# A change to a kernel

A Trainium2 kernel in raw Bass. Each change is traced through the code before it is run; then its result is given, and at the end why.

## The inputs

From the reference program:

~~~python
kernel_name = 'mk_vit_tower_d2_tok_img256_r4_98cb6f'
~~~

The reference program's inputs, by name, type and shape:

~~~text
x: float32 [64, 1, 128, 128]
L0_tok_W: float32 [7, 64]
L0_tok_b: float32 [64]
L0_attn_Wq: float32 [64, 64]
L0_attn_Wk: float32 [64, 64]
L0_attn_Wv: float32 [64, 64]
L0_attn_Wo: float32 [64, 64]
L0_ffn_ln1_w: float32 [64]
L0_ffn_ln2_w: float32 [64]
L0_ffn_wq: float32 [64, 64]
L0_ffn_wk: float32 [32, 64]
L0_ffn_wv: float32 [32, 64]
L0_ffn_wo: float32 [64, 64]
L0_ffn_router_w: float32 [8, 64]
L0_ffn_w1: float32 [8, 170, 64]
L0_ffn_w2: float32 [8, 64, 170]
L0_ffn_w3: float32 [8, 170, 64]
L1_attn_Wq: float32 [64, 256]
L1_attn_Wkv: float32 [64, 512]
L1_attn_Wout: float32 [256, 64]
L1_attn_bout: float32 [64]
L1_attn_Wg: float32 [64, 256]
L1_attn_bg: float32 [256]
L1_attn_lq1: float32 [16]
L1_attn_lk1: float32 [16]
L1_attn_lq2: float32 [16]
L1_attn_lk2: float32 [16]
L1_attn_ln_gamma: float32 [32]
L1_attn_ln_beta: float32 [32]
L1_ffn_router_w: float32 [8, 64]
L1_ffn_w1: float32 [8, 682, 64]
L1_ffn_w2: float32 [8, 64, 682]
L1_ffn_w3: float32 [8, 682, 64]
~~~

## The kernel

This version passes the check below. Parts that the changes do not touch are left out, as marked.

~~~python
import math
import numpy as np
import concourse.bass as bass
from concourse import mybir
from contextlib import ExitStack
B = 64
IMG = 128
SIDE = 8
L = SIDE * SIDE
C = 64
P = 128
NTOK = B * L
NT = NTOK // P
# ... lines 14 to 19 left out
NE = 8
# ... lines 21 to 23 left out
DV = 32
# ... lines 25 to 28 left out
ETOK = 256
NET = 40
RW_ = C + 2
assert NET % 8 == 0 and NET * ETOK >= 2 * NTOK + (NE - 1) * ETOK
MAPS = [(0, 0), (1, 0), (0, 1), (1, 1), (3, 2), (2, 3), (3, 3)]
def constants():
# ... lines 35 to 49 left out
    def add(name, a):
        full = np.zeros((P, a.shape[1]), np.float32)
# ... lines 52 to 89 left out
def build(nc, d, out, cols):
    F32, F16, I32, U32 = mybir.dt.float32, mybir.dt.float16, mybir.dt.int32, mybir.dt.uint32
    ALU, ACT, AX = mybir.AluOpType, mybir.ActivationFunctionType, mybir.AxisListType
    with ExitStack() as top:
        def tile(ctx, name, shape, dt=F32):
            return ctx.enter_context(nc.sbuf_tensor(name, shape, dt))
        phase_sems = []
        def sem(ctx, name):
            s = ctx.enter_context(nc.semaphore(name))
            if ctx is not top:
                phase_sems.append(s)
            return s
        def phase_block(ctx):
            def clear():
                for s in phase_sems:
                    nc.gpsimd.sem_clear(s)
                phase_sems.clear()
                nc.all_engine_barrier()
            ctx.callback(clear)
            return ctx.enter_context(nc.Block())
        def bc(ap, dims):
            return ap.unsqueeze(2).broadcast_to(list(ap.shape) + [dims])
        def over(ap, n):
            return ap.unsqueeze(1).broadcast_to([ap.shape[0], n, ap.shape[1]])
        PS = top.enter_context(nc.psum_tensor("PS", [P, 8, 512], F32))
        H = tile(top, "H", [P, NT, C])
        KC = tile(top, "KC", [P, sum(b - a for a, b in [cols[k] for k in cols])])
        def k(name, rows=P):
            a, b = cols[name]
            return KC[0:rows, a:b]
        ident = k("ident")
# ... lines 121 to 138 left out
        consts_ok = sem(top, "consts_ok")
        with ExitStack() as ctx:
# ... lines 141 to 158 left out
            img_in = [sem(ctx, f"img_in{i}") for i in range(B // NIM)]
            consts_in, weights_in = sem(ctx, "consts_in"), sem(ctx, "weights_in")
            prep_mm, prep_done, w_step = sem(ctx, "prep_mm"), sem(ctx, "prep_done"), sem(ctx, "w_step")
            lam_exp = sem(ctx, "lam_exp")
            rows_mm, rows_copied = sem(ctx, "rows_mm"), sem(ctx, "rows_copied")
            cols_mm, cols_copied = sem(ctx, "cols_mm"), sem(ctx, "cols_copied")
            tok_mm, tok_ready, tok_out, tok_in = (sem(ctx, n) for n in ("tok_mm", "tok_ready", "tok_out", "tok_in"))
            wd_ready = sem(ctx, "wd_ready")
# ... lines 167 to 169 left out
            def _(sp):
                sp.dma_start(KC[:], d["consts"]).then_inc(consts_in, 16)
                sp.dma_start(WT[:], d["L0_tok_W"]).then_inc(consts_in, 16)
                for i in range(B // NIM):
                    sp.dma_start(IM[:, i * NIM:(i + 1) * NIM, :],
                                 d["x"][i * NIM:(i + 1) * NIM].rearrange("b r c -> r b c")).then_inc(img_in[i], 16)
                tok_rows = tok_dram.rearrange("(t p x) c -> t p (x c)", p=P, x=SIDE)
                for t in range(NG // 2):
                    sp.wait_ge(tok_ready, t + 1)
                    sp.dma_start(tok_rows[t], HT[:, t, :]).then_inc(tok_out, 16)
                sp.wait_ge(tok_out, 16 * (NG // 2))
                sp.dma_start(H[:], tok_dram.rearrange("(t p) c -> p t c", p=P)).then_inc(tok_in, 16)
                sp.wait_ge(tok_in, 16)
            @block.scalar
            def _(act):
                for dst, name in ((RAW[:, 0, :], "L0_attn_Wq"), (RAW[:, 1, :], "L0_attn_Wk"), (RAW[:, 2, :], "L0_attn_Wv"),
                                  (RAW[:, 3, :], "L0_attn_WoT"), (RAW[:, 4, :], "L0_ffn_wq"), (WKR[:], "L0_ffn_wk"),
                                  (WV0R[:], "L0_ffn_wvT"), (WO0[:], "L0_ffn_woT"), (WQKVG[:], "L1_qkvg"), (BG[:], "L1_bg"),
                                  (WOUT[:], "L1_out"), (RW[:], "router"), (LNW[:], "ln_w"), (BTOK[:], "tok_b"),
                                  (BOUT[:], "bout"), (LNH[:], "ln_head"), (LQ[:], "lam_q")):
                    act.dma_start(dst, d[name]).then_inc(weights_in, 16)
                act.wait_ge(w_step, 3)
                nc.scalar.activation(LE[:], LS[:], ACT.Exp).then_inc(lam_exp, 1)
                for i in range(B // 16):
                    act.wait_ge(rows_mm, i + 1)
                    nc.scalar.activation(A1[:, i * 16:(i + 1) * 16, :].rearrange("p b o -> p (b o)"),
                                         PS[:, i % 4, :], ACT.Copy).then_inc(rows_copied, 1)
                    act.wait_ge(cols_mm, i + 1)
                    nc.scalar.activation(A2[:, :, i * P:(i + 1) * P].rearrange("p o (b y) -> p b o y", b=16),
                                         PS[0:32, 4 + i % 2, :].rearrange("p (b o y) -> p b o y", o=NOP, y=SIDE),
                                         ACT.Copy).then_inc(cols_copied, 1)
# ... lines 201 to 266 left out
                nc.vector.tensor_scalar(WK2[:], PS[0:C, 6, 256:384], LNW[:, 0:1], None, ALU.mult)
                nc.vector.tensor_scalar(WV0[:], WV0R[:], LNW[:, 0:1], None, ALU.mult).then_inc(prep_done, 1)
                for t in range(NG // 2):
                    dve.wait_ge(tok_mm, t + 1)
                    nc.vector.tensor_tensor(HT[:, t, :].rearrange("p (x c) -> p x c", x=SIDE),
                                            PS[:, t, :].rearrange("p (x c) -> p x c", x=SIDE),
                                            over(BTOK[:], SIDE), ALU.add).then_inc(tok_ready, 1)
        X2 = tile(top, "X2", [P, NT, C])
# ... lines 275 to 282 stand in the diff
            for what, n in zip(waits[0::2], counts):
                eng.wait_ge(what, n)
        class Norm:
            def __init__(self, ctx, name):
                self.total, self.ssq, self.var, self.rstd = (
                    tile(ctx, f"{name}_{f}", [P, STREAMS, GT]) for f in ("total", "ssq", "var", "rstd"))
                self.cen, self.sq, self.z = (tile(ctx, f"{name}_{f}", [P, STREAMS, GT, C]) for f in ("cen", "sq", "z"))
                self.total_ok, self.cen_ok, self.sq_ok, self.ssq_ok, self.var_ok, self.rstd_ok, self.z_ok = (
                    sem(ctx, f"{name}_{f}_ok") for f in ("total", "cen", "sq", "ssq", "var", "rstd", "z"))
# ... lines 292 to 307 left out
            def scale(self, dve, s, n):
                dve.wait_ge(self.rstd_ok, n)
                nc.vector.tensor_tensor(self.z[:, s], self.cen[:, s], bc(self.rstd[:, s], C), ALU.mult).then_inc(self.z_ok, 1)
        def tiles(a, g):
            return a[:, bass.ds(g * GT, GT), :]
        with ExitStack() as ctx:
# ... lines 314 to 318 left out
            filled, lnb_in = sem(ctx, "b_filled"), sem(ctx, "b_lnb_in")
            zT_mm, zT_ok, u_mm, u_ok, v_mm, v_ok, sc_mm, att_ok, ctx_mm, h_ok = (
                sem(ctx, "b_" + n) for n in ("zT_mm", "zT_ok", "u_mm", "u_ok", "v_mm", "v_ok", "sc_mm", "att_ok", "ctx_mm", "h_ok"))
            block = phase_block(ctx)
            @block.sync
            def _(sp):
                sp.dma_start(LNB[:], d["ln_rows"]).then_inc(lnb_in, 16)
                for rows in XD:
                    sp.dma_start(rows, d["empty"]).then_inc(filled, 16)
                sp.wait_ge(lnb_in, 16)
                sp.wait_ge(filled, 16 * len(XD))
            @block.vector
            def _(dve):
                with dve.Fori(0, NG // STREAMS) as it:
# ... lines 333 to 348 left out
                    for s, n in enumerate(ns):
                        dve.wait_ge(ctx_mm, n)
                        nc.vector.tensor_tensor(hs[s], hs[s], PS[:, 4 * s, 0:GT * C].rearrange("p (t c) -> p t c", c=C),
                                                ALU.add).then_inc(h_ok, 1)
            @block.scalar
            def _(act):
                with act.Fori(0, NG // STREAMS) as it:
                    ns = [it * STREAMS + s + 1 for s in range(STREAMS)]
                    for s, n in enumerate(ns):
                        ln.square(act, s, n)
                    for s, n in enumerate(ns):
                        act.wait_ge(zT_mm, n)
                        nc.scalar.activation(zT[:, s], PS[0:C, 4 * s, :], ACT.Copy).then_inc(zT_ok, 1)
                    for s, n in enumerate(ns):
                        act.wait_ge(u_mm, n)
                        nc.scalar.activation(uT[:, s], PS[0:C, 4 * s + 1, :], ACT.Copy).then_inc(u_ok, 1)
            @block.gpsimd
            def _(pool):
                with pool.Fori(0, NG // STREAMS) as it:
                    for s in range(STREAMS):
                        ln.power(pool, s, it * STREAMS + s + 1)
# ... lines 370 to 398 left out
        with ExitStack() as ctx:
# ... lines 400 to 418 left out
            (vz_ok, rq_ok, rr_ok, nz_ok, nT_mm, nT_ok, q_mm, k_mm, v_mm, q_ok, k_ok, kr_mm, kb_ok, vb_ok, sc_mm, sm_ok, mx_ok,
             sub_ok, exp_ok, eT_mm, eT_ok, av_mm, rs_ok, y_ok, yT_mm, yT_ok, o_mm, x2_ok, h_ok, init) = (sem(ctx, "c_" + n) for n in names)
# ... lines 421 to 478 left out
            def _(act):
                with act.Fori(0, NG // STREAMS) as it:
# ... lines 481 to 495 left out
                    for s, n in enumerate(ns):
                        act.wait_ge(eT_mm, n)
                        nc.scalar.activation(eT[:, s].rearrange("p t k l -> p (t k l)"),
                                             PS[:, 4 * s + 1:4 * s + 3, :].rearrange("p k n -> p (k n)"), ACT.Copy).then_inc(eT_ok, 1)
                    for s, n in enumerate(ns):
                        act.wait_ge(yT_mm, n)
                        nc.scalar.activation(yT[:, s], PS[0:C, 4 * s + 3, :], ACT.Copy).then_inc(yT_ok, 1)
            @block.gpsimd
            def _(pool):
                nc.gpsimd.memset(vb[:], 0.0).then_inc(init, 1)
                pool.wait_ge(init, 1)
                for h in range(2):
                    nc.gpsimd.memset(vb[h * L:(h + 1) * L, :, :, :, h, HD:HD + 1], 1.0).then_inc(init, 1)
                    pool.wait_ge(init, h + 2)
                with pool.Fori(0, NG // STREAMS) as it:
                    ns = [it * STREAMS + s + 1 for s in range(STREAMS)]
                    for s, n in enumerate(ns):
                        ln.power(pool, s, n)
                    for s, n in enumerate(ns):
                        pool.wait_ge(rq_ok, n)
                        nc.gpsimd.tensor_tensor(rr[:, s], rq[:, s], NHALF[:, 0:GT], ALU.pow).then_inc(rr_ok, 1)
# ... lines 517 to 576 left out
        def features(layer):
            src = X2 if layer == 0 else H
            with ExitStack() as ctx:
                nm = f"f{layer}"
# ... lines 581 to 583 left out
                zw_ok, row_ok, fT_mm, fT_ok, lg_mm, lg_ok = (
                    sem(ctx, f"{nm}_{n}") for n in ("zw_ok", "row_ok", "fT_mm", "fT_ok", "lg_mm", "lg_ok"))
                block = phase_block(ctx)
                @block.vector
                def _(dve):
                    with dve.Fori(0, NG // STREAMS) as it:
# ... lines 590 to 598 left out
                        for s, n in enumerate(ns):
                            ln.scale(dve, s, n)
                            dve.wait_ge(ln.z_ok, n)
                            nc.vector.tensor_tensor(zw[:, s], ln.z[:, s], over(LNB[:, layer, :], GT), ALU.mult).then_inc(zw_ok, 1)
                        for s, n in enumerate(ns):
                            dve.wait_ge(lg_mm, n)
                            nc.vector.tensor_copy(tiles(LG, gs[s]), PS[:, 4 * s + 1, 0:GT * NE].rearrange("p (t e) -> p t e", e=NE)).then_inc(lg_ok, 1)
                @block.scalar
                def _(act):
                    with act.Fori(0, NG // STREAMS) as it:
                        ns = [it * STREAMS + s + 1 for s in range(STREAMS)]
                        for s, n in enumerate(ns):
                            ln.square(act, s, n)
                        for s, n in enumerate(ns):
                            act.wait_ge(fT_mm, n)
                            nc.scalar.activation(fT[:, s], PS[0:C, 4 * s, :], ACT.Copy).then_inc(fT_ok, 1)
                            for c in range(2):
                                last = nc.scalar.activation(ROW[:, c, bass.ds((it * STREAMS + s) * GT, GT), 0:C], zw[:, s], ACT.Copy)
                            last.then_inc(row_ok, 1)
                @block.gpsimd
                def _(pool):
                    with pool.Fori(0, NG // STREAMS) as it:
                        for s in range(STREAMS):
                            ln.power(pool, s, it * STREAMS + s + 1)
                @block.tensor
                def _(pe):
                    with pe.Fori(0, NG // STREAMS) as it:
                        ns = [it * STREAMS + s + 1 for s in range(STREAMS)]
                        for s, n in enumerate(ns):
                            wait_apart(pe, zw_ok, n)
                            for t in range(GT):
                                last = nc.tensor.transpose(PS[0:C, 4 * s, t * P:(t + 1) * P], zw[:, s, t, :], ident)
                            last.then_inc(fT_mm, 1)
                        for s, n in enumerate(ns):
                            pe.wait_ge(fT_ok, n)
                            for t in range(GT):
                                last = nc.tensor.matmul(PS[:, 4 * s + 1, t * NE:(t + 1) * NE], fT[:, s, t * P:(t + 1) * P],
                                                        RW[:, layer, :], start=True, stop=True)
                            last.then_inc(lg_mm, 1)
        def experts(layer):
            hid = HID0 if layer == 0 else HID1
            full, rest = hid // P, hid % P
            wcols = (2 * full + 1) * P
# ... lines 642 to 648 stand in the diff
                stage = tile(ctx, nm + "_stage", [P, 2, wcols])
                whi = tile(ctx, nm + "_whi", [P, NE * wcols], F16)
                wlo = tile(ctx, nm + "_wlo", [P, NE * wcols], F16)
                w2 = tile(ctx, nm + "_w2", [P, NE * (full + 1) * C])
                xt = tile(ctx, nm + "_xt", [P, UN, 2, RW_])
                xs = tile(ctx, nm + "_xs", [P, UN, ETOK], F16)
                sil = tile(ctx, nm + "_sil", [P, PAIRS, 2 * ETOK])
                hid_t = tile(ctx, nm + "_hid", [P, PAIRS, 2 * ETOK])
                yg = tile(ctx, nm + "_yg", [P, UN, 2, C])
                yid = tile(ctx, nm + "_yid", [P, UN, 2], U32)
                y12 = tile(ctx, nm + "_y12", [P, 2, NT, C])
                rt = [tile(ctx, f"{nm}_rt{n}", [P, NT, NE]) for n in range(10)]
                rv = [tile(ctx, f"{nm}_rv{n}", [P, NT]) for n in range(6)]
                re = [tile(ctx, f"{nm}_re{n}", [P, NE]) for n in range(4)]
                of_tile = tile(ctx, nm + "_of_tile", [P, NET, NE])
                ex_f = tile(ctx, nm + "_ex_f", [P, NET])
# ... lines 665 to 681 stand in the diff
                    sp.dma_start(w2[:].rearrange("p (e n) -> p e n", e=NE), w2d.rearrange("e p j c -> p e (j c)")).then_inc(w2_in, 16)
                    for e in range(NE):
                        if e >= 2:
                            sp.wait_ge(wlo_ok, e - 1)
                        sp.dma_start(stage[:, e % 2, :], w13[e]).then_inc(w_in[e % 2], 16)
                    sp.wait_ge(sent, 16 * 2 * NT)
                    def load(a, n):
                        sp.dma_start(xt[:, a], rows_dram[bass.ds(n * ETOK, ETOK), :].rearrange("(b p) n -> p b n", p=P)).then_inc(x_in[a], 16)
                    for a in range(UN):
                        load(a, a)
                    with sp.Fori(0, NET // UN - 1) as it:
# ... lines 693 to 702 stand in the diff
                    for c in range(2):
                        for t in range(NT):
                            nc.gpsimd.indirect_dma_start(
                                out=rows_dram, out_offset=bass.IndirectOffsetOnAxis(ap=pos[:, c, t:t + 1], axis=0),
                                in_=ROW[:, c, t, :], in_offset=None).then_inc(sent, 16)
                    pool.wait_ge(sent, 16 * 2 * NT)
                    with pool.Fori(0, NET // UN) as it:
                        for a in range(UN):
                            wait_apart(pool, yg_ok, it * UN + a + 2)
                            for b in range(2):
                                nc.gpsimd.indirect_dma_start(
                                    out=out_dram, out_offset=bass.IndirectOffsetOnAxis(ap=yid[:, a, b:b + 1], axis=0),
                                    in_=yg[:, a, b, :], in_offset=None).then_inc(y_out[a], 16)
                            if a >= UN // 2:
                                pool.wait_ge(y_out[a - UN // 2], it * 32 + 32)
                                pool.sem_inc(y_free, 1)
                        for a in range(UN - UN // 2, UN):
                            pool.wait_ge(y_out[a], it * 32 + 32)
                            pool.sem_inc(y_free, 1)
                @block.scalar
                def _(act):
                    act.wait_ge(r_step, 2)
                    nc.scalar.activation(rt[0][:], rt[0][:], ACT.Exp).then_inc(r_exp, 1)
# ... lines 726 to 741 stand in the diff
                    both = rt[5][:].rearrange("p t e -> p (t e)")
                    nc.tensor.matmul(PS[:, 0, 0:NT * NE], k("before"), both, start=True, stop=True)
                    nc.tensor.matmul(PS[:, 1, 0:NT * NE], k("ones"), both, start=True, stop=True).then_inc(counted, 1)
# ... lines 745 to 757 stand in the diff
                                wait_apart(pe, xs_ok, it * UN + a + 1)
                            for v, j in enumerate(units[u]):
                                parts = ((0, j), (1, full + j)) if j < full else ((0, 2 * full),)
                                for bank, col in parts:
                                    o = PS[:, 2 * (q % PAIRS) + bank, v * ETOK:(v + 1) * ETOK]
                                    at = ex[a] * wcols + col * P
                                    nc.tensor.matmul(o, whi[:, bass.ds(at, P)], xs[:, a], start=True, stop=False)
                                    last = nc.tensor.matmul(o, wlo[:, bass.ds(at, P)], xs[:, a], start=False, stop=True)
                            last.then_inc(up_mm, 1)
                        def down(q):
                            a, u = seq[q]
                            pe.wait_ge(hid_ok, it * len(seq) + q + 1)
                            if u == 0:
                                pe.wait_ge(yg_ok, it * UN + a + 1)
                            for v, j in enumerate(units[u]):
# ... lines 773 to 789 stand in the diff
                def _(dve):
                    r_at = [0]
                    def step(ins):
                        r_at[0] += 1
                        ins.then_inc(r_step, 1)
                        dve.wait_ge(r_step, r_at[0])
                    tt, red = nc.vector.tensor_tensor, nc.vector.tensor_reduce
                    prob, prob2, w, one1, both, cum, cum2, one2, full_pos, tmp = rt[0], rt[1], rt[2], rt[3], rt[5], rt[6], rt[7], rt[4], rt[8], rt[9]
# ... lines 798 to 838 left out
                    for c, one in ((0, one1), (1, one2)):
# ... lines 840 to 842 left out
                        step(nc.vector.tensor_copy(ROW[:, c, :, C], k("token")[:, c * NT:(c + 1) * NT]))
                    step(tt(of_tile[:], over(end[:], NET), bc(k("tile_at"), NE), ALU.is_le))
                    step(red(ex_f[:], of_tile[:], op=ALU.add, axis=AX.X))
                    step(nc.vector.tensor_scalar(ex_f[:], ex_f[:], NE - 1.0, None, ALU.min))
                    nc.vector.tensor_copy(ex_i[:], ex_f[:]).then_inc(routed, 1)
                    for e in range(NE):
                        dve.wait_ge(whi_ok, e + 1)
                        nc.vector.scalar_tensor_tensor(out=wlo[:, e * wcols:(e + 1) * wcols], in0=stage[:, e % 2], scalar=WSCALE,
                                                       in1=whi[:, e * wcols:(e + 1) * wcols], op0=ALU.mult, op1=ALU.subtract)\
# ... lines 852 to 871 stand in the diff
                            if j2 < full:
                                last = nc.vector.tensor_tensor(hid_t[:, w], sil[:, w], PS[:, 2 * w + 1, :], ALU.mult)
                            else:
                                nc.vector.tensor_tensor(hid_t[:, w, 0:ETOK], sil[:, w, 0:ETOK], PS[:, 2 * w + 1, 0:ETOK], ALU.mult)
# ... lines 876 to 890 stand in the diff
            NC = 4
            CT = NT // NC
            with ExitStack() as ctx:
                nm = ctx_name
                total, ssq, rstd = (tile(ctx, f"{nm}_{f}", [P, NT]) for f in ("total", "ssq", "rstd"))
                cen, sq = (tile(ctx, f"{nm}_{f}", [P, NT, C]) for f in ("cen", "sq"))
                total_ok, cen_ok, sq_ok, ssq_ok, var_ok, rstd_ok, z_ok, zT_mm, zT_ok = (
                    sem(ctx, f"{nm}_{f}") for f in ("total_ok", "cen_ok", "sq_ok", "ssq_ok", "var_ok", "rstd_ok", "z_ok", "zT_mm", "zT_ok"))
                block = phase_block(ctx)
                part = [slice(c * CT, (c + 1) * CT) for c in range(NC)]
                @block.vector
                def _(dve):
                    for c in range(NC):
                        nc.vector.tensor_reduce(total[:, part[c]], src[:, part[c]], op=ALU.add, axis=AX.X).then_inc(total_ok, 1)
                        dve.wait_ge(total_ok, c + 1)
                        nc.vector.scalar_tensor_tensor(out=cen[:, part[c]], in0=bc(total[:, part[c]], C), scalar=-1.0 / C,
                                                       in1=src[:, part[c]], op0=ALU.mult, op1=ALU.add).then_inc(cen_ok, 1)
                    for c in range(NC):
                        dve.wait_ge(sq_ok, c + 1)
                        nc.vector.tensor_reduce(ssq[:, part[c]], sq[:, part[c]], op=ALU.add, axis=AX.X).then_inc(ssq_ok, 1)
                        dve.wait_ge(ssq_ok, c + 1)
                        nc.vector.tensor_scalar(ssq[:, part[c]], ssq[:, part[c]], 1.0 / C, eps, ALU.mult, ALU.add).then_inc(var_ok, 1)
                    for c in range(NC):
                        dve.wait_ge(rstd_ok, c + 1)
                        nc.vector.tensor_tensor(cen[:, part[c]], cen[:, part[c]], bc(rstd[:, part[c]], C), ALU.mult).then_inc(z_ok, 1)
                    for g in range(NG):
                        dve.wait_ge(zT_ok, g + 1)
                        nc.vector.tensor_tensor(dst[C:P, g * GTOK:(g + 1) * GTOK], PS[0:C, g, :], dst[0:C, g * GTOK:(g + 1) * GTOK], ALU.subtract)
                @block.scalar
                def _(act):
                    for c in range(NC):
                        act.wait_ge(cen_ok, c + 1)
                        nc.scalar.activation(sq[:, part[c]], cen[:, part[c]], ACT.Square).then_inc(sq_ok, 1)
                    for g in range(NG):
                        act.wait_ge(zT_mm, g + 1)
                        nc.scalar.activation(dst[0:C, g * GTOK:(g + 1) * GTOK], PS[0:C, g, :], ACT.Copy).then_inc(zT_ok, 1)
                @block.gpsimd
                def _(pool):
                    for c in range(NC):
                        pool.wait_ge(var_ok, c + 1)
                        nc.gpsimd.tensor_tensor(rstd[:, part[c]], ssq[:, part[c]], NHALF[:, 0:CT], ALU.pow).then_inc(rstd_ok, 1)
                @block.tensor
                def _(pe):
                    for g in range(NG):
                        pe.wait_ge(z_ok, g * GT // CT + 1)
                        for t in range(GT):
                            last = nc.tensor.transpose(PS[0:C, g, t * P:(t + 1) * P], cen[:, g * GT + t], ident)
                        last.then_inc(zT_mm, 1)
        e_ctx = ExitStack()
        with e_ctx:
# ... lines 941 to 944 left out
            with ExitStack() as ctx:
# ... lines 946 to 963 left out
                (init, zd_ok, piece_mm, hi_ok, piece_ok, qs_ok, qk_ok, sc_mm, mx_ok, sub_ok, exp_ok, eT_mm, eT_ok,
                 av_mm, rs_ok, o2_ok, o_ok, sq_ok, ss_ok, var_ok, or_ok) = (sem(ctx, "e_" + n) for n in names)
                block = phase_block(ctx)
                PIECES = [(kind, j) for j in range(NQ) for kind in "qk"] + [("v", j) for j in range(GB // 2)]
# ... lines 968 to 973 left out
                def _(pe):
                    def piece(g, par, i, n):
                        kind, j = PIECES[i]
                        wait_apart(pe, *((piece_ok, n) + ((zd_ok, g + 1) if kind == "v" else ())))
# ... lines 978 to 1000 left out
                    def turn(t, b):
                        for c in range(4):
                            last = nc.tensor.transpose(PS[:, EB + b, c * P:(c + 1) * P],
                                                       sc[:, t % 2, b, 2 * c:2 * c + 2, :].rearrange("p m l -> p (m l)"), ident)
                        last.then_inc(eT_mm, 1)
# ... lines 1006 to 1033 left out
                def _(dve):
# ... lines 1035 to 1055 left out
                    def low(g, par, i, n):
                        kind, j = PIECES[i]
# ... lines 1058 to 1068 left out
                    def spread(g, par, i, n):
                        kind, j = PIECES[i]
# ... lines 1071 to 1102 left out
                def _(act):
                    def high(g, par, i, n):
                        kind, j = PIECES[i]
                        act.wait_ge(piece_mm, n)
                        if kind == "q":
                            nc.scalar.activation(qs[:, j % 2], PS[:, JB, :], ACT.Copy, scale=HD ** -0.5 / WSCALE).then_inc(hi_ok, 1)
                        elif kind == "k":
                            nc.scalar.activation(kh[:, par, j], PS[:, JB, :], ACT.Copy, scale=1 / WSCALE).then_inc(hi_ok, 1)
                        else:
# ... lines 1112 to 1116 left out
                            act.sem_inc(hi_ok, 1)
                            last.then_inc(piece_ok, 1)
                    def spread(g, par, i, n):
                        kind, j = PIECES[i]
# ... lines 1121 to 1135 left out
                    with act.Fori(0, NT // TB) as it:
                        for t in range(TB):
                            n = it * TB + t
                            for b in range(2):
                                act.wait_ge(eT_mm, 2 * n + b + 1)
                                nc.scalar.activation(eT[:, b].rearrange("p m l -> p (m l)"), PS[:, EB + b, :], ACT.Copy).then_inc(eT_ok, 1)
# ... lines 1142 to 1149 left out
                def _(pool):
# ... lines 1151 to 1167 left out
                    nc.gpsimd.tensor_tensor(H[:], H[:], over(BOUT[:], NT), ALU.add).then_inc(init, 1)
                    pool.wait_ge(init, 4)
                    nc.gpsimd.memset(sq[:, 1], 0.0).then_inc(sq_ok, 1)
                    with pool.Fori(0, NT // TB) as it:
                        for t in range(TB):
# ... lines 1173 to 1179 left out
                            for b in range(2):
                                wait_apart(pool, *((or_ok, n + 1) if b == 0 else (o_ok, 2 * n + 1 + PRIME)), o2_ok, 2 * n + b + 2)
                                both = [o2[:, t % 2, b, u].rearrange("p m e -> p (m e)").unsqueeze(1) for u in range(2)]
                                nc.gpsimd.tensor_tensor(O[b * L:(b + 1) * L, bass.ds(n, 1), :], both[0], both[1], ALU.add).then_inc(o_ok, 1)
# ... lines 1184 to 1186 left out
                    pool.wait_ge(sq_ok, NT + 1)
                    power(0, NT)
            with ExitStack() as ctx:
# ... lines 1190 to 1192 left out
                on_ok, g_mm, sg_ok, oT_mm, og_ok, out_mm, h_ok = (
                    sem(ctx, "g_" + n) for n in ("on_ok", "g_mm", "sg_ok", "oT_mm", "og_ok", "out_mm", "h_ok"))
                block = phase_block(ctx)
                @block.vector
                def _(dve):
                    with dve.Fori(0, NG // STREAMS) as it:
                        ns = [it * STREAMS + s + 1 for s in range(STREAMS)]
                        for s, n in enumerate(ns):
                            nc.vector.tensor_tensor(on[:, s], tiles(O, n - 1).rearrange("p t (m e) -> p t m e", e=DV),
                                                    OR[:, bass.ds((n - 1) * GT + 1, GT), :].unsqueeze(3).broadcast_to([P, GT, NH1, DV]), ALU.mult).then_inc(on_ok, 1)
                        for s, n in enumerate(ns):
                            dve.wait_ge(sg_ok, n)
                            dve.wait_ge(oT_mm, n)
                            nc.vector.tensor_tensor(og[:, s], sg[:, s], PS[:, 4 * s + 2:4 * s + 4, :], ALU.mult).then_inc(og_ok, 1)
                        for s, n in enumerate(ns):
                            dve.wait_ge(out_mm, n)
                            h = tiles(H, n - 1)
                            nc.vector.tensor_tensor(h, h, PS[:, 4 * s, 0:GT * C].rearrange("p (t c) -> p t c", c=C), ALU.add).then_inc(h_ok, 1)
                @block.scalar
                def _(act):
                    with act.Fori(0, NG // STREAMS) as it:
                        for s in range(STREAMS):
                            act.wait_ge(g_mm, it * STREAMS + s + 1)
                            for hf in range(2):
                                last = nc.scalar.activation(sg[:, s, hf], PS[:, 4 * s + hf, :], ACT.Sigmoid, scale=1 / WSCALE, bias=BG[:, hf:hf + 1])
                            last.then_inc(sg_ok, 1)
                @block.tensor
                def _(pe):
                    pe.sem_inc(h_ok, 1)
                    with pe.Fori(0, NG // STREAMS) as it:
                        ns = [it * STREAMS + s + 1 for s in range(STREAMS)]
                        for s, n in enumerate(ns):
                            wait_apart(pe, h_ok, it * STREAMS + 1)
# ... lines 1226 to 1229 left out
                        for s, n in enumerate(ns):
                            wait_apart(pe, on_ok, n)
                            for t in range(GT):
                                for hf in range(2):
                                    last = nc.tensor.transpose(PS[:, 4 * s + 2 + hf, t * P:(t + 1) * P],
                                                               on[:, s, t, 4 * hf:4 * hf + 4].rearrange("p m e -> p (m e)"), ident)
                            last.then_inc(oT_mm, 1)
                        for s, n in enumerate(ns):
                            wait_apart(pe, og_ok, n)
                            for t in range(GT):
                                for i, (src, w) in enumerate(((og, 0), (sg, 1))):
                                    for hf in range(2):
                                        last = nc.tensor.matmul(PS[:, 4 * s, t * C:(t + 1) * C], src[:, s, hf, t * P:(t + 1) * P],
                                                                WOUT2[:, w, hf], start=(i == 0 and hf == 0), stop=(i == 1 and hf == 1))
# ... lines 1244 to 1256 stand in the diff
    from concourse import mybir as _mybir
# ... lines 1258 to 1264 stand in the diff
    def twice(w):
        return _np.repeat(w.reshape(C, -1, 1, C), 2, 2).reshape(C, -1)
    def up_weights(w1, w3):
        ne, hid, c = w1.shape
        full = hid // P * P
        t1, t3 = w1.transpose(0, 2, 1), w3.transpose(0, 2, 1)
        last = _np.zeros((ne, c, P), w1.dtype)
        last[:, :, 0:hid - full] = t1[:, :, full:]
# ... lines 1273 to 1281 left out
    host = {
# ... lines 1283 to 1297 left out
        "ln_head": _np.tile(_np.stack([a["L1_attn_ln_gamma"], a["L1_attn_ln_beta"]], 1), (P // DV, 1)),
# ... lines 1299 to 1312 left out
~~~

## The check

Each version is built for the chip and then run in the instruction-level simulator with its race detector on. The run must end, and the outputs must be finite and agree with the reference within bounds. A version can fail by a data race, a semaphore race, a deadlock, NaN or inf, wrong values, a read of memory that it has not written, or a refusal by the build. The simulator fills memory that was never written with NaN and refuses most reads of bytes that still belong to an earlier tile.

## Change 1, to the kernel above

~~~diff
--- before.py
+++ after.py
@@ -275,8 +275,8 @@
         LG = tile(top, "LG", [P, NT, NE])
         ROW = tile(top, "ROW", [P, 2, NT, RW_])
         LNB = tile(top, "LNB", [P, 2, C])
-        XD = [nc.dram_tensor(f"rows{n}", ((NET + 1) * ETOK, RW_), F32, kind="Internal").ap() for n in range(2)]
-        YD = [nc.dram_tensor(f"outs{n}", (2 * NTOK + (NET + 1) * ETOK, C), F32, kind="Internal").ap() for n in range(2)]
+        XD = [nc.dram_tensor(f"rows{n}", ((NET + 2) * ETOK, RW_), F32, kind="Internal").ap() for n in range(2)]
+        YD = [nc.dram_tensor(f"outs{n}", (2 * NTOK + (NET + 2) * ETOK, C), F32, kind="Internal").ap() for n in range(2)]
         def wait_apart(eng, *waits):
             counts = [eng.snap(eng.to_reg(n)) for n in waits[1::2]]
             eng.wait_ge(consts_ok, 1)
@@ -642,7 +642,7 @@
             units = [(j, j + 1) for j in range(0, full - 1, 2)] + [(full - 1, full)]
             U, LAG, UN = len(units), 2, 8
             PAIRS = 3
-            YB = 6
+            OUT_BANK, TURN_BANK = 6, 7
             rows_dram, out_dram = XD[layer], YD[layer]
             with ExitStack() as ctx:
                 nm = f"x{layer}"
@@ -665,17 +665,21 @@
                 ex_i = tile(ctx, nm + "_ex_i", [P, NET], I32)
                 pos = tile(ctx, nm + "_pos", [P, 2, NT], U32)
                 (whi_ok, wlo_ok, r_step, r_exp, picked, counted, routed, xT_mm, hi_ok, xs_ok, up_mm, sil_ok, hid_ok, y_mm, yg_ok,
-                 pre_in, sent, y_in, y_free) = (
+                 sent, y_free, y_sum, h_ok, out_done) = (
                     sem(ctx, f"{nm}_{n}") for n in ("whi_ok", "wlo_ok", "r_step", "r_exp", "picked", "counted", "routed", "xT_mm", "hi_ok",
-                                                     "xs_ok", "up_mm", "sil_ok", "hid_ok", "y_mm", "yg_ok", "pre_in", "sent", "y_in", "y_free"))
+                                                     "xs_ok", "up_mm", "sil_ok", "hid_ok", "y_mm", "yg_ok", "sent", "y_free", "y_sum", "h_ok", "out_done"))
                 w_in = [sem(ctx, f"{nm}_w_in{i}") for i in range(2)]
                 w2_in = sem(ctx, nm + "_w2_in")
+                NC = 4
+                part = [slice(c * NT // NC, (c + 1) * NT // NC) for c in range(NC)]
+                y_in = [sem(ctx, f"{nm}_y_in{c}") for c in range(NC)]
                 x_in = [sem(ctx, f"{nm}_x_in{i}") for i in range(UN)]
                 y_out = [sem(ctx, f"{nm}_y_out{i}") for i in range(UN)]
                 block = phase_block(ctx)
                 seq = [(a, u) for a in range(UN) for u in range(U)]
+                AHEAD = 2 if U == 1 else 1
                 def turned(a):
-                    return PS[0:C, 2 * ((a * U - 1) % PAIRS) + 1, ETOK:2 * ETOK]
+                    return PS[0:C, TURN_BANK, a % 2 * ETOK:(a % 2 + 1) * ETOK]
                 @block.sync
                 def _(sp):
                     w13, w2d = d[f"w13_{layer}"], d[f"w2_{layer}"]
@@ -693,10 +697,20 @@
                         for a in range(UN):
                             sp.wait_ge(yg_ok, it * UN + a + 2)
                             load(a, (it + 1) * UN + a)
+                    for a in range(AHEAD):
+                        sp.wait_ge(yg_ok, NET - UN + a + 2)
+                        load(a, NET + a)
                     for a in range(UN):
                         sp.wait_ge(y_out[a], 32 * (NET // UN))
-                    sp.dma_start(y12[:].rearrange("p k t c -> p (k t) c"), out_dram[0:2 * NTOK, :].rearrange("(t p) c -> p t c", p=P))\
-                      .then_inc(y_in, 16)
+                    for c in range(NC):
+                        tok = out_dram[0:2 * NTOK, :].rearrange("(k t p) c -> p k t c", k=2, p=P)
+                        for kk in range(2):
+                            sp.dma_start(y12[:, kk, part[c]], tok[:, kk, part[c]]).then_inc(y_in[c], 16)
+                    if layer == 1:
+                        for c in range(NC):
+                            sp.wait_ge(h_ok, c + 1)
+                            sp.dma_start(out.rearrange("(t p) c -> p t c", p=P)[:, part[c]], H[:, part[c]]).then_inc(out_done, 16)
+                        sp.wait_ge(out_done, 16 * NC)
                 @block.gpsimd
                 def _(pool):
                     pool.wait_ge(routed, 1)
@@ -726,16 +740,17 @@
                     for e in range(NE):
                         act.wait_ge(w_in[e % 2], 16 * (e // 2 + 1))
                         nc.scalar.activation(whi[:, e * wcols:(e + 1) * wcols], stage[:, e % 2], ACT.Copy, scale=WSCALE).then_inc(whi_ok, 1)
+                    def split(a, n):
+                        act.wait_ge(xT_mm, n + a + 1)
+                        nc.scalar.activation(xs[0:C, a % UN], turned(a), ACT.Copy).then_inc(hi_ok, 1)
+                    for a in range(AHEAD):
+                        split(a, 0)
                     with act.Fori(0, NET // UN) as it:
-                        def split(a):
-                            act.wait_ge(xT_mm, it * UN + a + 1)
-                            nc.scalar.activation(xs[0:C, a], turned(a), ACT.Copy).then_inc(hi_ok, 1)
-                        split(0)
                         for q, (a, u) in enumerate(seq):
-                            if u == U - 1 and a + 1 < UN:
-                                split(a + 1)
                             act.wait_ge(up_mm, it * len(seq) + q + 1)
                             nc.scalar.activation(sil[:, q % PAIRS], PS[:, 2 * (q % PAIRS), :], ACT.Silu, scale=1.0 / WSCALE).then_inc(sil_ok, 1)
+                            if u == 0:
+                                split(a + AHEAD, it * UN)
                 @block.tensor
                 def _(pe):
                     pe.wait_ge(picked, 1)
@@ -745,13 +760,16 @@
                     pe.wait_ge(wlo_ok, NE)
                     pe.wait_ge(w2_in, 16)
                     pe.wait_ge(routed, 1)
+                    def turn(a, rows_in, split_before):
+                        wait_apart(pe, x_in[a % UN], rows_in, *((xs_ok, split_before) if split_before is not None else ()))
+                        for b in range(2):
+                            last = nc.tensor.transpose(turned(a)[:, b * P:(b + 1) * P], xt[:, a % UN, b, 0:C], ident)
+                        last.then_inc(xT_mm, 1)
+                    for a in range(AHEAD):
+                        turn(a, 16, a if a > 0 else None)
                     with pe.Fori(0, NET // UN) as it:
-                        ex = [pe.value_load(ex_i[0:1, bass.ds(it * UN + a, 1)], min_val=0, max_val=NE - 1) for a in range(UN)]
-                        def turn(a):
-                            wait_apart(pe, x_in[a], it * 16 + 16)
-                            for b in range(2):
-                                last = nc.tensor.transpose(turned(a)[:, b * P:(b + 1) * P], xt[:, a, b, 0:C], ident)
-                            last.then_inc(xT_mm, 1)
+                        _, ex = nc.values_load_multi_w_load_instructions(ex_i[0:1, bass.ds(it * UN, UN)], engines=[mybir.EngineType.PE],
+                                                                         min_val=0, max_val=NE - 1)
                         def up(q):
                             a, u = seq[q]
                             if u == 0:
@@ -773,17 +791,17 @@
                                 rows = P if j < full else rest
                                 for b in range(2):
                                     last = nc.tensor.matmul(
-                                        PS[:, YB + b, 0:C], hid_t[0:rows, q % PAIRS, v * ETOK + b * P:v * ETOK + (b + 1) * P],
-                                        w2[0:rows, bass.ds(ex[a] * ((full + 1) * C) + j * C, C)], start=(j == 0), stop=(j == full))
+                                        PS[:, OUT_BANK, b * C:(b + 1) * C], hid_t[0:rows, q % PAIRS, v * ETOK + b * P:v * ETOK + (b + 1) * P],
+                                        w2[0:rows, bass.ds(ex[a] * ((full + 1) * C) + j * C, C)], start=(j == 0 and b == 0), stop=(j == full and b == 1))
                             if u == U - 1:
                                 last.then_inc(y_mm, 1)
-                        turn(0)
                         nq = len(seq)
                         for q in range(nq + LAG):
                             if q < nq:
                                 up(q)
-                                if seq[q][1] == U - 1 and seq[q][0] + 1 < UN:
-                                    turn(seq[q][0] + 1)
+                                if seq[q][1] == 0:
+                                    a = seq[q][0] + AHEAD
+                                    turn(a, it * 16 + (16 if a < UN else 32), it * UN + a)
                             if q >= LAG:
                                 down(q - LAG)
                 @block.vector
@@ -852,20 +870,19 @@
                             .then_inc(wlo_ok, 1)
                     dve.sem_inc(yg_ok, 1)
                     dve.sem_inc(y_free, UN)
+                    def split(a, n):
+                        dve.wait_ge(hi_ok, n + a + 1)
+                        nc.vector.tensor_tensor(xs[C:P, a % UN], turned(a), xs[0:C, a % UN], ALU.subtract).then_inc(xs_ok, 1)
+                    for a in range(AHEAD):
+                        split(a, 0)
                     with dve.Fori(0, NET // UN) as it:
-                        def split(a):
-                            dve.wait_ge(hi_ok, it * UN + a + 1)
-                            nc.vector.tensor_tensor(xs[C:P, a], turned(a), xs[0:C, a], ALU.subtract).then_inc(xs_ok, 1)
                         def gated(a):
                             dve.wait_ge(y_free, it * UN + a + 1)
                             dve.wait_ge(y_mm, it * UN + a + 1)
                             nc.vector.tensor_copy(yid[:, a], xt[:, a, :, C])
-                            last = nc.vector.tensor_tensor(yg[:, a], PS[:, YB:YB + 2, 0:C], bc(xt[:, a, :, C + 1], C), ALU.mult)
+                            last = nc.vector.tensor_tensor(yg[:, a], PS[:, OUT_BANK, 0:2 * C].rearrange("p (b c) -> p b c", b=2), bc(xt[:, a, :, C + 1], C), ALU.mult)
                             last.then_inc(yg_ok, 1)
-                        split(0)
                         for q, (a, u) in enumerate(seq):
-                            if u == U - 1 and a + 1 < UN:
-                                split(a + 1)
                             dve.wait_ge(sil_ok, it * len(seq) + q + 1)
                             last = None
                             j, j2, w = *units[u], q % PAIRS
@@ -876,15 +893,18 @@
                                 last = nc.vector.tensor_tensor(hid_t[0:rest, w, ETOK:], sil[0:rest, w, ETOK:],
                                                                PS[C:C + rest, 2 * w, ETOK:], ALU.mult)
                             last.then_inc(hid_ok, 1)
+                            if u == 0:
+                                split(a + AHEAD, it * UN)
                             if q >= LAG and seq[q - LAG][1] == U - 1:
                                 gated(seq[q - LAG][0])
                         for a, u in seq[-LAG:]:
                             if u == U - 1:
                                 gated(a)
-                    dve.wait_ge(y_in, 16)
-                    nc.vector.tensor_tensor(y12[:, 0], y12[:, 0], y12[:, 1], ALU.add).then_inc(r_step, 1)
-                    dve.wait_ge(r_step, r_at[0] + 1)
-                    nc.vector.tensor_tensor(H[:], H[:], y12[:, 0], ALU.add).then_inc(r_step, 1)
+                    for c in range(NC):
+                        dve.wait_ge(y_in[c], 32)
+                        nc.vector.tensor_tensor(y12[:, 0, part[c]], y12[:, 0, part[c]], y12[:, 1, part[c]], ALU.add).then_inc(y_sum, 1)
+                        dve.wait_ge(y_sum, c + 1)
+                        nc.vector.tensor_tensor(H[:, part[c]], H[:, part[c]], y12[:, 0, part[c]], ALU.add).then_inc(h_ok, 1)
         features(0)
         experts(0)
         def norm_phase(ctx_name, src, eps, dst):
@@ -1244,13 +1264,6 @@
                             last.then_inc(out_mm, 1)
         features(1)
         experts(1)
-        with ExitStack() as ctx:
-            out_done = sem(ctx, "out_done")
-            block = phase_block(ctx)
-            @block.sync
-            def _(sp):
-                sp.dma_start(out.rearrange("(t p) c -> p t c", p=P), H[:]).then_inc(out_done, 16)
-                sp.wait_ge(out_done, 16)
 def kernel(**inputs):
     import numpy as _np
     import concourse.bacc as _bacc
@@ -1258,7 +1271,7 @@
     from concourse.bass_utils import run_bass_kernel_spmd as _run
     a = {n: _np.asarray(v) for n, v in inputs.items()}
     consts, cols = constants()
-    empty = _np.zeros(((NET + 1) * ETOK, RW_), _np.float32)
+    empty = _np.zeros(((NET + 2) * ETOK, RW_), _np.float32)
     empty[:, C] = 2 * NTOK + _np.arange(len(empty))
     def rows(v):
         return _np.broadcast_to(v[None], (P,) + v.shape)
~~~

### Trace

1. Hunks in order.
 - XD and YD grow from NET+1 to NET+2 blocks.
 - YB (banks 6 and 7) becomes OUT_BANK 6 and TURN_BANK 7.
 - Semaphores: `pre_in` goes, `y_in` becomes four, and `y_sum`, `h_ok`, `out_done` are new. `AHEAD` is new, and `turned(a)` is a half of bank 7.
 - SP: AHEAD extra loads, y12 in four chunks, and the store of `out` for layer 1.
 - ACT: `split` moves to after the Silu of u == 0.
 - PE: `turn` runs ahead with a second wait, `ex` comes from one multi-load, and `down` puts both halves in bank 6.
 - DVE: `split` moves, `gated` reads bank 6, and the final sum is chunked.
 - The last output block goes, and `empty` grows.

2. DRAM sizes. The extra loads are `load(a, NET + a)` with a up to 1, so the last rows are 41*256 to 42*256. XD has 42*256 rows. Who writes them? `sp.dma_start(rows, d["empty"])` fills XD, `empty` now has (NET+2)*ETOK rows, and `sp.wait_ge(filled, 16 * len(XD))` ends it. Index column C runs up to 2*NTOK+42*256-1, inside YD. The extra tiles are turned and split but never reach `gated`. Bounds and initialisation close.

3. Loads and `x_in`. Slot 0 receives 16 at the start, four more in the Fori (4 trips, to 80), and one extra (96). `turn` asks for `it * 16 + (16 if a < UN else 32)`: at it=0, a=8 that is 32; at it=2, 64; at it=4, 96. With AHEAD=2, slot 1 has the same counts. In-loop a from AHEAD to 7 asks for 16*(it+1), met by the initial load and the it trips so far. The extra load waits `yg_ok >= NET - UN + a + 2`, which is 34 for a=0. With the initial increment of 1, that is 33 tiles gated, so tile 32 in slot 0 is finished. Could two loads on one slot be in flight and blur the count? No: `yg_ok` for a tile follows its transpose, which followed its own `x_in` wait.

4. Bank 7. Halves alternate, but both halves share bank and quadrants, and the Trainium skill's PSUM page says that a PE write beside a reader of the same bank and quadrant is an error even at disjoint columns. Does turn(T+1) overlap the reads of turn(T)? `turn(a, ..., it * UN + a)` waits xs_ok >= T for global tile T, so all T earlier DVE splits are complete; each of those followed `hi_ok`, the ACT read. In the prologue, turn(1) waits xs_ok >= 1. ACT's read of tile T starts only after `xT_mm` T+1, so ACT and DVE never read together either: DVE's read waits on `hi_ok`, and ACT's next read waits on a turn that waits on DVE. No conflict.

5. Bank 6 accumulation. For j=0, b=0 `start` is set; b=1 has none. By the same page a first matmul clears the bits of the whole 2 KiB bank over its written quadrants, and the next matmul without it overwrites where bits are clear. The output spans 128 partitions, so all four quadrants are cleared. The sequence is (0,b0 start), (0,b1 overwrites), (1,b0 adds), (1,b1 adds), to `stop` at j=full, b=1. With U=1 the only unit is (0,1), so both j values occur together; with U=2 or 3, later units add. Columns 0:64 and 64:128 are disjoint. `u == 0` waits yg_ok >= T+1, meaning T tiles gated, before tile T clears the bank. The read `PS[:, OUT_BANK, 0:2 * C]` as (b c) matches the columns written, after `y_mm`. Does a row-tile clash arise from K=rest after K=128? A full-height matmul and one from row 0 overlap in rows, so they are not disjoint row tiles running side by side. Closed.

6. Deadlock, U=1, AHEAD=2, LAG=2. Prologue: PE turn(0), ACT split(0), DVE split(0) gives xs_ok 1; PE turn(1), then xs_ok 2.
 - q=0: up(0) needs xs_ok 1; turn(2) needs 2. ACT Silu(0), split(2); DVE hid(0), split(2), xs_ok 3.
 - q=1: up(1), turn(3) needs 3.
 - q=2: up(2), turn(4) needs 4, from split(3) at DVE q=1; then down(0). DVE q=2: hid(2), split(4), gated(0), which needs down(0), already issued with no wait on gated(0).
 - q=3: up(3), turn(5), down(1) needs yg_ok 2, from gated(0).
 - q=6: turn(8) needs slot 0 reloaded, which needs yg_ok 2. gated(0) ran at q=2.
 - it=4, q=6 and 7: turn(40) and turn(41) need the extra loads, released by gated(32) and gated(33) at q=2 and 3. No cycle.

7. Deadlock, U of 2 or more, AHEAD=1. At u == 0 PE does up, turn(T+1) needing xs_ok T+1, already met by that up's own wait. ACT then does Silu and split(T+1), and DVE does hid and split(T+1), before any u=1 work. At q with u=0 DVE's split precedes `gated`, while PE's turn precedes `down`. The orders agree. At a=7, turn(8) uses slot 0, long gated. Closed.

8. Buffer reuse. ACT writes xs slot (a+AHEAD)%8 after up_mm of tile T; the old reader is tile T+AHEAD-8, earlier in PE order, and the Trainium skill states that matmuls complete in program order. Banks 2*(q%3) for up(q): down(q-3) ran at q-1 and waited hid_ok for q-3, so DVE and, through sil_ok, ACT are done. Across trips, both trailing downs run before the next up(0). Does the removed tie of `turned` to these banks lose anything? It was a reader only; it now has its own bank.

9. `ex`. It reads ex_i[0:1, it*8 .. it*8+7], at most column 39, after `pe.wait_ge(routed, 1)`. The call's signature and return pair lie outside the printed lines; the range equals that of the eight loads removed. `turn` in the prologue passes integers to `wait_apart`, which converts by `eng.to_reg(n)`.

10. Tail. y_out[a] reaches 32*5 after five trips with two scatters, so YD is written before the y12 loads. NT=32 gives chunks of 8; "(k t p)" with k=2 gives t=32, the same rows as before. `y_in[c]` gets 16+16 and is waited at 32, so both DMAs have landed whichever finishes first. The add into y12 waits `y_sum` c+1 before H reads it. SP waits `h_ok` c+1, and H chunk c is not written again. `out_done` is waited at 64, the full sum of four stores. The removed block held only that store and its wait, both replaced. In layer 0 nobody waits `h_ok`; H is next used after `phase_block`'s `clear` and barrier.

11. Operands. DVE's split keeps one PSUM input and one SBUF input, both at partition 0, output at 64. `gated` has one PSUM tensor. No name shadows `out` or `k` in the SP code, where the loop uses `kk`. SBUF does not grow.

12. Weighing. The riskiest accesses are the shared bank 7, closed by `it * UN + a` on `xs_ok`, and the shared accumulation bank 6, closed by `start=(j == 0 and b == 0)`. The multi-load call remains as builder behaviour not seen. No fault was reached on any traced schedule; the forecast is a pass.

Verdict before the run: it passes the check (chance of passing: 85 in 100).

### Result

The version passed the check.

## Why change 1 passed

A near version failed with a data race:

~~~text
PsumBankConflict: PSUM bank conflict (core 0): DVE READ(PS) and the earlier PE WRITE(PS) both use PSUM bank 1, partitions 0-31, and nothing orders them: the earlier instruction is PE instruction #818 and engine DVE is only synchronized with PE instructions through #808.
Prior Instruction I-1956 :  PE Matmult out=[dt.float32@PS_set+896:[[4096, 64], [1, 128]]] in=[dt.float32@KC_set:[[1308, 128], [1, 128]], dt.float32@x0_xt_set+462:[[1056, 128], [1, 64]]] start_tensor_calc=True stop_tensor_calc=True is_transpose=True tile_size=(128, 64) tile_position=(0, 0)  update:S[x0_xT_mm]++1
[cut]
~~~

From that version to this one:

~~~diff
--- before.py
+++ after.py
@@ -643,5 +643,5 @@
             U, LAG, UN = len(units), 2, 8
             PAIRS = 3
-            YB = 6
+            OUT_BANK, TURN_BANK = 6, 7
             rows_dram, out_dram = XD[layer], YD[layer]
             with ExitStack() as ctx:
@@ -680,5 +680,5 @@
                 AHEAD = 2 if U == 1 else 1
                 def turned(a):
-                    return PS[0:C, 2 * (a % PAIRS if U == 1 else PAIRS - 1) + 1, ETOK:2 * ETOK]
+                    return PS[0:C, TURN_BANK, a % 2 * ETOK:(a % 2 + 1) * ETOK]
                 @block.sync
                 def _(sp):
@@ -761,11 +761,11 @@
                     pe.wait_ge(w2_in, 16)
                     pe.wait_ge(routed, 1)
-                    def turn(a, rows_in):
-                        wait_apart(pe, x_in[a % UN], rows_in)
+                    def turn(a, rows_in, split_before):
+                        wait_apart(pe, x_in[a % UN], rows_in, *((xs_ok, split_before) if split_before is not None else ()))
                         for b in range(2):
                             last = nc.tensor.transpose(turned(a)[:, b * P:(b + 1) * P], xt[:, a % UN, b, 0:C], ident)
                         last.then_inc(xT_mm, 1)
                     for a in range(AHEAD):
-                        turn(a, 16)
+                        turn(a, 16, a if a > 0 else None)
                     with pe.Fori(0, NET // UN) as it:
                         _, ex = nc.values_load_multi_w_load_instructions(ex_i[0:1, bass.ds(it * UN, UN)], engines=[mybir.EngineType.PE],
@@ -792,6 +792,6 @@
                                 for b in range(2):
                                     last = nc.tensor.matmul(
-                                        PS[:, YB + b, 0:C], hid_t[0:rows, q % PAIRS, v * ETOK + b * P:v * ETOK + (b + 1) * P],
-                                        w2[0:rows, bass.ds(ex[a] * ((full + 1) * C) + j * C, C)], start=(j == 0), stop=(j == full))
+                                        PS[:, OUT_BANK, b * C:(b + 1) * C], hid_t[0:rows, q % PAIRS, v * ETOK + b * P:v * ETOK + (b + 1) * P],
+                                        w2[0:rows, bass.ds(ex[a] * ((full + 1) * C) + j * C, C)], start=(j == 0 and b == 0), stop=(j == full and b == 1))
                             if u == U - 1:
                                 last.then_inc(y_mm, 1)
@@ -802,5 +802,5 @@
                                 if seq[q][1] == 0:
                                     a = seq[q][0] + AHEAD
-                                    turn(a, it * 16 + (16 if a < UN else 32))
+                                    turn(a, it * 16 + (16 if a < UN else 32), it * UN + a)
                             if q >= LAG:
                                 down(q - LAG)
@@ -881,5 +881,5 @@
                             dve.wait_ge(y_mm, it * UN + a + 1)
                             nc.vector.tensor_copy(yid[:, a], xt[:, a, :, C])
-                            last = nc.vector.tensor_tensor(yg[:, a], PS[:, YB:YB + 2, 0:C], bc(xt[:, a, :, C + 1], C), ALU.mult)
+                            last = nc.vector.tensor_tensor(yg[:, a], PS[:, OUT_BANK, 0:2 * C].rearrange("p (b c) -> p b c", b=2), bc(xt[:, a, :, C + 1], C), ALU.mult)
                             last.then_inc(yg_ok, 1)
                         for q, (a, u) in enumerate(seq):
~~~

The easiest place to break was where `turn(a)` puts its transposes, since PE now runs AHEAD tiles early. The Trainium skill's PSUM page makes a PE write beside another engine's access to one bank and quadrant an error, even at disjoint columns.

The near version put `turned(a)` in bank `2 * (a % PAIRS if U == 1 else PAIRS - 1) + 1`. Its message names a transpose at `PS_set+896`: 896 = 512 + 256 + 128, the second half of a tile with a % 3 = 0, in bank 1. The DVE read is likely that of `PS[:, 2 * w + 1, 0:ETOK]` with w = 0: `turn(3)`, issued after `up(1)`, has no wait on the product of q = 0. Six matmuls per `up` and two transposes per `turn` fit #808 as the end of `up(0)` and #818 as the end of `turn(3)`.

Here `TURN_BANK` is 7, which no `up` uses and which `OUT_BANK` left free by packing both outputs into bank 6. Both halves of bank 7 share quadrants, so `turn(a, ..., it * UN + a)` waits on `xs_ok` until the DVE split of every earlier tile is done. In bank 6, `start=(j == 0 and b == 0)` clears the bits once per tile.

The older kernel shared these banks too, but its DVE ran `split(a + 1)` before the product.

On a chip. No chip run of this version is shown, and a pass in the simulator leaves that open.

The trace in hindsight. The forecast was right. Step 4 decided it: bank 7 belongs to the transposes, and `xs_ok` orders each one after the earlier splits. Step 5 closed bank 6.

Step 8 is false where it says of `turned` "It was a reader only": `nc.tensor.transpose(turned(a)...` writes it from PE, and that write is what collided in the near version. Its conclusion stands, because bank 7 is now separate.

Step 9 left the signature of the multi-load as unseen builder behaviour; the pass settles that it builds and gives usable indices. The counts 96 and 34 in step 3 and 64 in step 10 hold on a recount.

To carry over. When transposes are issued further ahead into a PSUM bank, list every other engine's access to that bank and quadrant, disjoint columns included, and find the wait that orders each with the early write.
